# A change to a kernel

A Trainium2 kernel in raw Bass. Each change is traced through the code before it is run; then its result is given, and at the end why.

## The inputs

From the reference program:

~~~python
kernel_name = 'mk_adj_preln_d2_adj_r2_9b021c'
_drawn_inputs = setup_inputs
def setup_inputs(seed: int=0):
    np.random.seed(seed)
    _w = jnp.asarray
    def _rec_inputs():
        import jax
        import jax.numpy as jnp
        _gk = jax.random.key(seed)
        x = -0.0005207 + 1.001 * jax.random.normal(jax.random.fold_in(_gk, 1), (8192, 128), jnp.float32)
        _a = jax.random.bernoulli(jax.random.fold_in(_gk, 2), 0.00195312, (8192, 8192))
        _a = jnp.logical_or(_a, jnp.swapaxes(_a, -1, -2))
        _a = jnp.logical_or(_a, jnp.eye(8192, dtype=bool))
        adj = _a.astype(jnp.int32)
        return (x, adj)
    x, adj = _rec_inputs()
    def _L0_gnn_setup():
        import jax, jax.numpy as jnp
        import numpy as np
        N = 4096
        F_IN = 128
        F_OUT = 128
        ALPHA = 0.2
        NEG_BIG = -9000000000000000.0
        key = jax.random.key(seed)
        k1, k2, k3, k4 = jax.random.split(key, 4)
        h = jax.random.normal(k1, (N, F_IN), dtype=jnp.float32)
        adj = jax.random.randint(k2, (N, N), 0, 2, dtype=jnp.int32)
        W = jax.random.normal(k3, (F_IN, F_OUT), dtype=jnp.float32) * (1.414 / np.sqrt(F_IN))
        a = jax.random.normal(k4, (2 * F_OUT, 1), dtype=jnp.float32) * (1.414 / np.sqrt(2 * F_OUT))
        return {'h': h, 'adj': adj, 'W': W, 'a': a}
    _L0_gnn_all = _L0_gnn_setup()
    _L0_gnn_in = {k: v for k, v in _L0_gnn_all.items() if k in ('W', 'a')}
    del _L0_gnn_all
    def _L1_gnn_setup():
        import jax, jax.numpy as jnp
        import numpy as np
        N, D, H = (4096, 128, 128)
        KEEP_RATIO = 0.5
        TEMP = 1.0
        COS_EPS = 0.0001
        NEG = -9000000000000000.0
        def _cos_normalize(x):
            n = jnp.linalg.norm(x, axis=-1, keepdims=True)
            return x / jnp.maximum(n, COS_EPS)
        key = jax.random.key(seed)
        k1, k2, k3, k4 = jax.random.split(key, 4)
        features = jax.random.normal(k1, (N, D), dtype=jnp.float32)
        adj = jax.random.randint(k2, (N, N), 0, 2, dtype=jnp.int32)
        Wq = jax.random.normal(k3, (H, D), dtype=jnp.float32) * 0.001
        Wk = jax.random.normal(k4, (H, D), dtype=jnp.float32) * 0.001
        return {'features': features, 'adj': adj, 'Wq': Wq, 'Wk': Wk}
    _L1_gnn_all = _L1_gnn_setup()
    _L1_gnn_in = {k: v for k, v in _L1_gnn_all.items() if k in ('Wq', 'Wk')}
    del _L1_gnn_all
    return {'x': x, 'adj': adj, 'L0_gnn_W': _L0_gnn_in['W'], 'L0_gnn_a': _L0_gnn_in['a'], 'L1_gnn_Wq': _L1_gnn_in['Wq'], 'L1_gnn_Wk': _L1_gnn_in['Wk']}
def setup_inputs(seed=0):
    import zlib
    import numpy as np
    out = dict(_drawn_inputs(seed))
    spreads = {}
    factors = {}
    for name, (base, spread) in spreads.items():
        noise = np.random.default_rng([zlib.crc32(name.encode()), seed]).standard_normal(out[name].shape)
        drawn = base * np.exp(spread * noise) if base else spread * noise
        out[name] = jnp.asarray(drawn.astype(out[name].dtype))
    for name, factor in factors.items():
        out[name] = (out[name] * factor).astype(out[name].dtype)
    return out
~~~

## The kernel

This version passes the check below. Parts that the changes do not touch are left out, as marked.

~~~python
import numpy as np
import concourse.bass as bass
from concourse import mybir
from contextlib import ExitStack
F32, F16, I32 = mybir.dt.float32, mybir.dt.float16, mybir.dt.int32
ALU = mybir.AluOpType
ACT = mybir.ActivationFunctionType
AX = mybir.AxisListType
N, D, P = 8192, 128, 128
T = N // P
IW = 512
NI = N // IW
NJ = T // 2
STEP = 2048
RING = 4
LAG = 3
C0 = 1024
NC0 = N // C0
IT0 = C0 // P
G0 = T // (STEP // C0) // RING
IT1 = IW // P
SPREAD = 6
G1 = T // (STEP // IW) // RING
VW = D + 2
UW = 2 * D + 2
EPS = 1e-5
ALPHA = 0.2
LIFT = 30.0
EMPTY = 1e-36
COS_EPS = 1e-4
UNIT = 64.0
TINY = 1e-30
LN = ("diff", "total", "m2", "dsq", "between", "var", "rstd", "nbias")
EPI0 = ("den", "neg", "elu", "x1", "stats") + LN + ("hi", "lo")
EPI1 = ("some", "max", "recip", "scale", "keep", "kept", "y")
def graph_layers(nc, x, adj, w, wt, a, wqk, out):
    ctx = ExitStack()
    with ctx:
        def sb(name, shape, dt=F32):
            return ctx.enter_context(nc.sbuf_tensor(name, shape, dt))
        def sem(name):
            return ctx.enter_context(nc.semaphore(name))
        a_rows = nc.dram_tensor("a_rows", [T, P], F32, kind="Internal").ap()
        x1_dram = nc.dram_tensor("x1_dram", [P, N], F32, kind="Internal").ap()
        h_dram = nc.dram_tensor("h_dram", [P, N], F32, kind="Internal").ap()
        ident = sb("ident", [P, P])
# ... lines 47 to 54 left out
        ab_col = sb("ab_col", [P, 2, T])
        ab_max = sb("ab_max", [P, 2])
        ab_top = sb("ab_top", [P, 2])
        shift = sb("shift", [P, 6])
# ... lines 59 to 64 left out
        p_ring = sb("p_ring", [P, RING, STEP])
        r_ring = sb("r_ring", [P, 2, C0])
        v_buf = sb("v_buf", [P, T * VW])
        q_buf = sb("q_buf", [P, 2, N], F16)
        u_buf = sb("u_buf", [P, T, UW], F16)
        hl_buf = sb("hl_buf", [P, 2, RING, STEP], F16)
        v0 = v_buf[:, :].rearrange("p (t c) -> p t c", c=VW)
        k_buf = v_buf[:, 0:N].bitcast(F16).rearrange("p (s n) -> p s n", s=2)
        xs = q_buf[:, :, :].rearrange("p s n -> p (s n)").bitcast(F32)
        scratch = hl_buf[:, :, :, :].rearrange("p s r n -> p (s r n)").bitcast(F32)
        z_buf = scratch[:, 0:C0]
        e_buf = scratch[:, C0:2 * C0]
        h_buf = scratch[:, 2 * C0:3 * C0]
        flat = p_ring[:, :, :].rearrange("p r n -> p (r n)")
        h_ring = flat[:, 0:2 * IW].rearrange("p (r n) -> p r n", r=2)
        ht_ring = flat[:, 2 * IW:4 * IW].rearrange("p (r n) -> p r n", r=2)
        sq_buf = flat[:, 4 * IW:6 * IW]
        qk_ring = flat[:, 6 * IW:10 * IW].rearrange("p (r n) -> p r n", r=2)
        w_ext = flat[:, 10 * IW:10 * IW + VW]
        wt_sb = flat[:, 11 * IW:11 * IW + P]
        at_sb = flat[0:T, 12 * IW:12 * IW + P]
        stats1 = flat[:, 13 * IW:13 * IW + 6 * T].rearrange("p (t s) -> p t s", s=6)
        e_x1 = r_ring[:, 0, 0:IW]
        e_h = r_ring[:, 0, IW:2 * IW]
        e_t = r_ring[:, 1, 0:IW]
        e_y = r_ring[:, 1, IW:2 * IW]
        bank = ctx.enter_context(nc.psum_tensor("bank", [P, 8, 512], F32))
        s_w = sem("weights_in")
        s_x = [sem(f"x_in{i}") for i in range(4)]
# ... lines 94 to 97 left out
        s_stats = sem("ln1_statistics")
# ... lines 99 to 101 left out
        s_h1t = sem("h1t_ready")
# ... lines 103 to 105 left out
        s_ab = sem("ab_step")
        s_top = sem("ab_top_ready")
        s_exp0 = sem("factors_ready")
        s_at = sem("a_transposed")
        s_atc = sem("a_rows_copied")
        s_aw = sem("a_rows_written")
        s_rin = [sem("r_in0"), sem("r_in1")]
        s_r = sem("r_ready")
# ... lines 114 to 117 left out
        s_even = sem("even_tile_ready")
        s_p = sem("weights_ready")
        s_used = sem("weights_used")
        s_acc = sem("layer0_sums_ready")
        s_free = sem("layer0_sums_read")
# ... lines 123 to 125 left out
        s_hw = sem("h_written")
        s_hm = [sem("h_in0"), sem("h_in1")]
        s_ht = sem("ht_ready")
        s_htc = sem("ht_copied")
        s_qk = sem("qk_ready")
        s_sq = sem("squares_ready")
        s_n2 = sem("norm_step")
# ... lines 133 to 135 left out
        s_hi = sem("qk_high")
        s_lo = sem("qk_low")
# ... lines 138 to 149 left out
        def acc0(par, it):
            b, k = 3 * par + it // 3, it % 3
            return bank[:, b, k * (D + 1):(k + 1) * (D + 1)]
        def acc0_group(par, b):
            n = min(3, IT0 - 3 * b)
            return bank[:, 3 * par + b, 0:n * (D + 1)].rearrange("p (n c) -> p n c", n=n)
        def acc1(par, it):
            return bank[:, 4 + 2 * par + it // 2, (it % 2) * (D + 1):(it % 2 + 1) * (D + 1)]
        def p0(k):
            return p_ring[:, k, :].rearrange("p (b j n) -> p b j n", b=2, j=2)
        def chunks0(eng, chunk):
            chunk(0, 0)
            with eng.Fori(0, (NC0 - 2) // 2) as pair:
                chunk(2 * pair + 1, 1)
                chunk(2 * pair + 2, 0)
            chunk(NC0 - 1, 1)
# ... lines 166 to 171 left out
        SN0 = NC0 * G0
        @block.sync
        def _(sp):
            for i in range(4):
                q = slice(i * N // 4, (i + 1) * N // 4)
                sp.dma_start(xs[:, q], x[:, q]).then_inc(s_x[i], 16)
            sp.dma_start(w_ext[:, 0:D], w).then_inc(s_w, 16)
            sp.dma_start(wt_sb[:, :], wt).then_inc(s_w, 16)
            sp.dma_start(a_sb[:, :], a).then_inc(s_w, 16)
            sp.dma_start(wqk_sb[:, :], wqk).then_inc(s_w, 16)
            adj_lanes = adj.rearrange("b j p n -> p b j n")
            def load0(c, j, k):
                sp.dma_start(adj_ring[:, k, :].rearrange("p (b j n) -> p b j n", b=2, j=1),
                             adj_lanes[:, bass.ds(2 * c, 2), bass.ds(j, 1), :]).then_inc(s_adj[k], 16)
            def load1(i, j, k):
                sp.dma_start(adj_ring[:, k, :].rearrange("p (b j n) -> p b j n", b=1, j=2),
                             adj_lanes[:, bass.ds(i, 1), bass.ds(2 * j, 2), :]).then_inc(s_adj[k], 16)
            for k in range(RING):
                load0(0, k, k)
            sp.wait_ge(s_atc, 1)
            sp.dma_start(a_rows[:, :], at_sb[:, :]).then_inc(s_aw, 16)
            sp.wait_ge(s_aw, 16)
            a_flat = a_rows.rearrange("t p -> (t p)")
            def load_r(c, par):
                row = a_flat[bass.ds(c * C0, C0)].rearrange("(o n) -> o n", o=1)
                sp.dma_start(r_ring[:, par, :], row.to_broadcast([P, C0])).then_inc(s_rin[par], 16)
            load_r(0, 0)
            def chunk(c, par):
                first = isinstance(c, int) and c == 0
                last = isinstance(c, int) and c == NC0 - 1
                def group(g):
                    for k in range(RING):
                        sp.wait_ge(s_p, RING * (G0 * c + g - 1) + k + 1)
                        load0(c, RING * g + k, k)
                if not first:
                    group(0)
                if not last:
                    if not first:
                        sp.wait_ge(s_p, RING * G0 * c)
                    load_r(c + 1, 1 - par)
                with sp.Fori(0, G0 - 1) as h:
                    group(h + 1)
            chunks0(sp, chunk)
            sp.wait_ge(s_hw, 16 * (NC0 - 1))
            def load_h(g, r):
                sp.dma_start(h_ring[:, r, :], h_dram[:, bass.ds(g * IW, IW)]).then_inc(s_hm[r], 16)
            sp.wait_ge(s_used, RING * SN0)
            load_h(0, 0)
            load_h(1, 1)
            for k in range(RING):
                load1(0, k, k)
            with sp.Fori(0, NI // 2 - 2) as gg:
                for r in range(2):
                    sp.wait_ge(s_ht, 2 * gg + r + 1)
                    load_h(2 * gg + r + 2, r)
            sp.wait_ge(s_hw, 16 * NC0)
            for r in range(2):
                sp.wait_ge(s_ht, NI - 3 + r)
                load_h(NI - 2 + r, r)
            def chunk1(i, par):
                first = isinstance(i, int) and i == 0
                def group(g):
                    for k in range(RING):
                        sp.wait_ge(s_m, RING * (G1 * i + g - 1) + k + 1)
                        load1(i, RING * g + k, k)
# ... lines 237 to 242 left out
        def _(pool):
            nc.gpsimd.memset(ident[:, :], 0.0).then_inc(s_ident, 1)
            pool.wait_ge(s_ident, 1)
            nc.gpsimd.affine_select(out=ident[:, :], in_=ident[:, :], compare_op=ALU.not_equal, fill=1.0,
                                    base=0, pattern=[[-1, P]], channel_multiplier=1).then_inc(s_ident, 1)
            nc.gpsimd.memset(empty_w[:, :], EMPTY).then_inc(s_const, 1)
            nc.gpsimd.memset(u_buf[:, :, D:D + 2], 1.0).then_inc(s_const, 1)
            pool.wait_ge(s_ab, 4)
            nc.gpsimd.partition_all_reduce(ab_top[:, :], ab_max[:, :], P, bass.bass_isa.ReduceOp.max).then_inc(s_top, 1)
        @block.scalar
        def _(act):
            act.wait_ge(s_wa, 1)
            nc.scalar.activation(w_ext[:, D:VW], bank[:, 7, 0:2], ACT.Copy).then_inc(s_wa_sb, 1)
            def norm1(g, r):
                act.nop(nofuse=True)
# ... lines 258 to 262 left out
            def evac1(g, r):
                act.wait_ge(s_wh, g + 1)
                act.nop(nofuse=True)
                for b in range(2):
                    src = bank[:, 2 + 2 * r + b, 0:2 * VW].rearrange("p (n c) -> p n c", n=2)
                    ins = nc.scalar.activation(v0[:, bass.ds(4 * g + 2 * b, 2), :], src, ACT.Copy)
                ins.then_inc(s_whc, 1)
            for q in range(4):
# ... lines 271 to 277 left out
                with act.Fori(2 * q, 2 * q + (1 if q == 0 else 2)) as h:
                    for r in range(2):
                        g = 2 * h + r if q == 0 else 2 * h + r - 2
                        act.wait_ge(s_h1t, g + 1)
                        norm1(g + 2, r)
                        evac1(g, r)
            evac1(T // 4 - 2, 0)
            evac1(T // 4 - 1, 1)
            act.wait_ge(s_at, 1)
            nc.scalar.activation(at_sb[:, :], bank[0:T, 6, 0:P], ACT.Copy).then_inc(s_atc, 1)
            act.wait_ge(s_ab, 12)
            nc.scalar.activation(f_col[:, :], ab_col[:, 1, :], ACT.Exp, bias=shift[:, 2:3]).then_inc(s_exp0, 1)
            nc.scalar.activation(s_col[:, :], ab_col[:, 1, :], ACT.Exp, bias=shift[:, 3:4], scale=ALPHA).then_inc(s_exp0, 1)
            act.wait_ge(s_exp0, 2)
            nc.scalar.activation(ns_col[:, :], s_col[:, :], ACT.Copy, scale=-1.0).then_inc(s_exp0, 1)
            act.wait_ge(s_exp0, 3)
            def row_factor(c, par):
                act.wait_ge(s_rin[par], 16 * ((c - par) // 2 + 1) if isinstance(c, int) else 8 * (c - par) + 16)
                nc.scalar.activation(r_ring[:, par, :], r_ring[:, par, :], ACT.Exp, bias=shift[:, 4:5],
                                     scale=1.0 - ALPHA).then_inc(s_r, 1)
            row_factor(0, 0)
            def epilogue(c, par):
                at = lambda step: len(EPI0) * c + EPI0.index(step) + 1
                def quotient():
                    act.wait_ge(s_ev, at("den"))
                    for it in range(IT0):
                        ins = nc.scalar.activation(z_buf[:, it * P:(it + 1) * P], acc0(par, it)[:, 0:D], ACT.Copy,
                                                   scale=den[:, 0, it:it + 1])
                    ins.then_inc(s_free, 1)
                def exponential():
                    act.wait_ge(s_ev, at("neg"))
                    nc.scalar.activation(e_buf, e_buf, ACT.Exp).then_inc(s_ea, 1)
                def root():
                    act.wait_ge(s_ev, at("x1"))
                    act.dma_start(x1_dram[:, bass.ds(c * C0, C0)], xs[:, bass.ds(c * C0, C0)]).then_inc(s_x1w, 16)
                    act.wait_ge(s_ev, at("var"))
                    nc.scalar.activation(small[:, 4, 0:IT0], small[:, 3, 0:IT0], ACT.Sqrt).then_inc(s_ea, 1)
                def normalised():
                    act.wait_ge(s_ev, at("nbias"))
                    if not (isinstance(c, int) and c == 0):
                        act.wait_ge(s_hw, 16 * c)
                    act.nop(nofuse=True)
                    for it in range(IT0):
                        ins = nc.scalar.activation(h_buf[:, it * P:(it + 1) * P], xs[:, bass.ds(c * C0 + it * P, P)],
                                                   ACT.Relu, bias=nbias[:, it:it + 1], scale=rstd[:, it:it + 1])
                    ins.then_inc(s_ea, 1)
                    act.wait_ge(s_ea, 3 * c + 3)
                    act.dma_start(h_dram[:, bass.ds(c * C0, C0)], h_buf).then_inc(s_hw, 16)
                return quotient, exponential, root, normalised
            def chunk(c, par):
                first = isinstance(c, int) and c == 0
                last = isinstance(c, int) and c == NC0 - 1
                parts = {} if first else {(g + 1, 1): part for g, part in enumerate(epilogue(c - 1, 1 - par))}
                if not last:
                    parts[SPREAD - 1, 1] = lambda: row_factor(c + 1, 1 - par)
                def group(g, peeled=False):
                    for k in range(RING):
                        n = RING * (G0 * c + g) + k
                        j = 2 * (RING * g + k) + 1
                        if not (first and peeled):
                            act.wait_ge(s_used, n - RING + 1)
                            act.nop(nofuse=True)
                        dst = p0(k)[:, :, 1, :]
                        row = r_ring[:, par, :].rearrange("p (b n) -> p b n", b=2)
                        nc.scalar.activation(dst, row, ACT.Relu, bias=ns_col[:, bass.ds(j, 1)],
                                             scale=f_col[:, bass.ds(j, 1)]).then_inc(s_half, 1)
                        act.wait_ge(s_half, n + 1)
                        act.nop(nofuse=True)
                        nc.scalar.activation(dst, dst, ACT.Identity, bias=s_col[:, bass.ds(j, 1)]).then_inc(s_odd, 1)
                        if isinstance(g, int) and (g, k) in parts:
                            parts[g, k]()
                if first:
                    act.wait_ge(s_r, 1)
                else:
                    act.wait_ge(s_r, c + 1)
                for g in range(SPREAD):
                    group(g, peeled=(g == 0))
                with act.Fori(0, G0 - SPREAD) as h:
                    group(h + SPREAD)
            chunks0(act, chunk)
            quotient, exponential, ln_root, normalised = epilogue(NC0 - 1, 1)
            quotient()
            act.wait_ge(s_x1w, 16 * (NC0 - 1))
            def copy_ht(g, r):
                act.wait_ge(s_ht, g + 1)
                nc.scalar.activation(ht_ring[:, r, :], bank[:, r, :], ACT.Copy).then_inc(s_htc, 1)
            def square(g, r):
                act.wait_ge(s_qk, g + 1)
                nc.scalar.activation(sq_buf, bank[:, 2 + 2 * r:4 + 2 * r, :].rearrange("p b n -> p (b n)"),
                                     ACT.Square).then_inc(s_sq, 1)
            def high(g):
                act.wait_ge(s_qt, g + 1)
                act.nop(nofuse=True)
                nc.scalar.activation(q_buf[:, 0, bass.ds(g * IW, IW)], bank[:, 6, :], ACT.Copy).then_inc(s_hi, 1)
                nc.scalar.activation(k_buf[:, 0, bass.ds(g * IW, IW)], bank[:, 7, :], ACT.Copy).then_inc(s_hi, 1)
            def root(g):
                act.wait_ge(s_n2, 3 * g + 1)
                nc.scalar.activation(norm[:, 1, :], norm[:, 0, :], ACT.Sqrt).then_inc(s_nr, 1)
            def block_of(g, r):
                copy_ht(g + 1, r)
                act.wait_ge(s_n2, 3 * (g - 1) + 1)
                square(g, 1 - r)
                root(g)
                high(g - 1)
            copy_ht(0, 0)
            copy_ht(1, 1)
            exponential()
            square(0, 0)
            root(0)
            block_of(1, 0)
            ln_root()
            block_of(2, 1)
            normalised()
            block_of(3, 0)
            block_of(4, 1)
            act.wait_ge(s_x1w, 16 * NC0)
            with act.Fori(0, NI // 2 - 3) as gg:
                for r in range(2):
                    block_of(2 * gg + r + 5, r)
            act.wait_ge(s_n2, 3 * (NI - 2) + 1)
            square(NI - 1, 1)
            root(NI - 1)
            high(NI - 2)
            high(NI - 1)
            def exps(n, k):
                for hf in range(2):
                    act.wait_ge(s_s, 2 * n + hf + 1)
                    nc.scalar.activation(p_ring[:, k, hf * 1024:(hf + 1) * 1024],
                                         bank[:, 2 * hf:2 * hf + 2, :].rearrange("p b n -> p (b n)"), ACT.Exp,
                                         scale=1.0 / (UNIT * UNIT)).then_inc(s_e, 1)
            def high_part(n, k):
                act.wait_ge(s_m, n + 1)
# ... lines 410 to 412 left out
                def quotient():
                    act.wait_ge(s_fv, at("scale"))
                    for it in range(IT1):
                        ins = nc.scalar.activation(e_t[:, it * P:(it + 1) * P], acc1(par, it)[:, 0:D], ACT.Copy,
                                                   scale=den[:, 3, it:it + 1])
                    ins.then_inc(s_ofree, 1)
# ... lines 419 to 446 left out
        def _(dve):
            V = nc.vector
# ... lines 449 to 461 left out
            def scale_bias(lo, hi, at, done):
                V.reciprocal(rstd[:, lo:hi], small[:, 4, lo:hi]).then_inc(done, 1)
                dve.wait_ge(done, at("rstd"))
                V.scalar_tensor_tensor(nbias[:, lo:hi], small[:, 1, lo:hi], -0.5, rstd[:, lo:hi],
                                       ALU.mult, ALU.mult).then_inc(done, 1)
            def copy_h1t(g, r, start=False):
                dve.wait_ge(s_h1t, g + 1)
                if not start:
                    dve.wait_ge(s_wh, g - 1)
                V.tensor_copy(ht_ring[:, r, :], bank[:, r, :]).then_inc(s_h1c, 1)
            ln_at = lambda q: (lambda step: len(LN) * q + LN.index(step) + 1)
            def statistics(q):
                dve.wait_ge(s_x[q], 16)
                with dve.Fori(4 * q, 4 * q + 4) as g:
                    for k in range(4):
                        t = 4 * g + k
                        ins = V.bn_stats(stats1[:, bass.ds(t, 1), :].rearrange("p o s -> p (o s)"),
                                         xs[:, bass.ds(t * P, P)])
                    ins.then_inc(s_stats, 1)
                dve.wait_ge(s_stats, 4 * (q + 1))
                variance(stats1, 16 * q, 16 * q + 16, ln_at(q), s_stat)
            for q in range(4):
                statistics(q)
                dve.wait_ge(s_sd, q + 1)
                scale_bias(16 * q, 16 * q + 16, ln_at(q), s_stat)
                if q:
                    with dve.Fori(0, 2) as h:
                        for r in range(2):
                            copy_h1t(4 * q - 2 + 2 * h + r, r)
                else:
                    copy_h1t(0, 0, True)
                    copy_h1t(1, 1, True)
            copy_h1t(T // 4 - 2, 0)
            copy_h1t(T // 4 - 1, 1)
            dve.wait_ge(s_whc, T // 4)
            V.tensor_copy(ab_col[:, 0, :], v0[:, :, D]).then_inc(s_ab, 1)
            V.tensor_copy(ab_col[:, 1, :], v0[:, :, D + 1]).then_inc(s_ab, 1)
            dve.wait_ge(s_ab, 2)
            V.reduce_max(ab_max[:, 0:1], ab_col[:, 0, :], AX.X).then_inc(s_ab, 1)
            V.reduce_max(ab_max[:, 1:2], ab_col[:, 1, :], AX.X).then_inc(s_ab, 1)
            V.memset(v0[:, :, D], 1.0).then_inc(s_ab, 1)
            dve.wait_ge(s_top, 1)
            top_a, top_b = ab_top[:, 0:1], ab_top[:, 1:2]
            V.tensor_tensor(shift[:, 0:1], top_a, top_b, ALU.add).then_inc(s_ab, 1)
            V.tensor_scalar(shift[:, 2:3], top_b, -1.0, LIFT, ALU.mult, ALU.add).then_inc(s_ab, 1)
            V.tensor_scalar(shift[:, 3:4], top_b, -ALPHA, 2 * LIFT, ALU.mult, ALU.add).then_inc(s_ab, 1)
            V.tensor_scalar(shift[:, 4:5], top_b, 1.0 - ALPHA, LIFT, ALU.mult, ALU.add).then_inc(s_ab, 1)
            dve.wait_ge(s_ab, 9)
            V.tensor_scalar(shift[:, 1:2], shift[:, 0:1], 1.0 - ALPHA, 0.0, ALU.mult, ALU.max).then_inc(s_ab, 1)
            dve.wait_ge(s_ab, 10)
            V.tensor_tensor(shift[:, 3:4], shift[:, 3:4], shift[:, 1:2], ALU.subtract).then_inc(s_ab, 1)
# ... lines 513 to 555 left out
                def group(g, peeled=False):
                    for k in range(RING):
                        turn = G0 * c + g
                        n = RING * turn + k
                        j = 2 * (RING * g + k)
                        if not (first and peeled):
                            dve.wait_ge(s_used, n - RING + 1)
                        row = r_ring[:, par, :].rearrange("p (b n) -> p b n", b=2)
                        V.tensor_scalar(p0(k)[:, :, 0, :], row, f_col[:, bass.ds(j, 1)], s_col[:, bass.ds(j, 1)],
                                        ALU.mult, ALU.max).then_inc(s_even, 1)
                        dve.wait_ge(s_even, n + 1)
                        dve.wait_ge(s_odd, n + 1)
                        dve.wait_ge(s_adj[k], 16 * (turn + 1))
                        V.scalar_tensor_tensor(p_ring[:, k, :], adj_ring[:, k, :], 0.0, p_ring[:, k, :],
                                               ALU.is_gt, ALU.mult).then_inc(s_p, 1)
                        if isinstance(g, int) and (g, k) in parts:
                            parts[g, k]()
# ... lines 573 to 580 left out
            denominators, negative, residual, scales, split = epilogue(NC0 - 1, 1)
            denominators()
            negative()
            def norms(g, r):
                dve.wait_ge(s_sq, g + 1)
                V.reduce_sum(norm[:, 0, :], sq_buf.rearrange("p (v f) -> p v f", f=D), AX.X).then_inc(s_n2, 1)
            def scaled(g, r, start=False):
                dve.wait_ge(s_nr, g + 1)
                if not start:
                    dve.wait_ge(s_qt, g - 1)
                V.tensor_scalar(norm[:, 2, :], norm[:, 1, :], COS_EPS, 1.0 / UNIT, ALU.max, ALU.mult).then_inc(s_n2, 1)
                dve.wait_ge(s_n2, 3 * g + 2)
                V.reciprocal(norm[:, 3, :], norm[:, 2, :]).then_inc(s_n2, 1)
                dve.wait_ge(s_n2, 3 * g + 3)
                src = bank[:, 2 + 2 * r:4 + 2 * r, :].rearrange("p b n -> p (b n)").rearrange("p (v f) -> p v f", f=D)
                V.tensor_tensor(qk_ring[:, r, :].rearrange("p (v f) -> p v f", f=D), src,
                                norm[:, 3, :].unsqueeze(2).to_broadcast([P, 8, D]), ALU.mult).then_inc(s_qn, 1)
            def low(g):
                for i, buf in enumerate((q_buf, k_buf)):
                    dve.wait_ge(s_hi, 2 * g + i + 1)
                    at = bass.ds(g * IW, IW)
                    V.tensor_tensor(buf[:, 1, at], bank[:, 6 + i, :], buf[:, 0, at], ALU.subtract).then_inc(s_lo, 1)
            def block_of(g, r, start=False):
                norms(g, 1 - r)
                scaled(g, 1 - r, start)
                low(g - 1)
            norms(0, 0)
            scaled(0, 0, True)
            residual()
            block_of(1, 0, True)
            scales()
            block_of(2, 1)
            split()
            block_of(3, 0)
            block_of(4, 1)
            with dve.Fori(0, NI // 2 - 3) as gg:
                for r in range(2):
                    block_of(2 * gg + r + 5, r)
            norms(NI - 1, 1)
            scaled(NI - 1, 1)
            low(NI - 2)
            low(NI - 1)
            def mask(n, k, turn):
                dve.wait_ge(s_e, 2 * n + 2)
                dve.wait_ge(s_adj[k], 16 * (SN0 + turn + 1))
                V.scalar_tensor_tensor(p_ring[:, k, :], adj_ring[:, k, :], 0.0, p_ring[:, k, :],
                                       ALU.is_gt, ALU.mult).then_inc(s_m, 1)
# ... lines 628 to 680 left out
        def _(pe):
            mm = nc.tensor.matmul
            pe.wait_ge(s_w, 64)
            mm(bank[:, 7, 0:2], wt_sb[:, :], a_sb[:, :], start=True, stop=True).then_inc(s_wa, 1)
            pe.wait_ge(s_ident, 2)
            def transpose(src, r, done):
                for k in range(4):
                    f = slice(k * P, (k + 1) * P)
                    ins = nc.tensor.transpose(bank[:, r, f], src[:, r, f], ident[:, :])
                ins.then_inc(done, 1)
            def t1(g, r, start=False):
                pe.wait_ge(s_h1, g + 1)
                if not start:
                    pe.wait_ge(s_h1c, g - 1)
                transpose(h_ring, r, s_h1t)
            def project(g, r, start=False):
                pe.wait_ge(s_h1c, g + 1)
                if not start:
                    pe.wait_ge(s_whc, g - 1)
                for k in range(4):
                    ins = mm(bank[:, 2 + 2 * r + k // 2, (k % 2) * VW:(k % 2 + 1) * VW],
                             ht_ring[:, r, k * P:(k + 1) * P], w_ext[:, :], start=True, stop=True)
                ins.then_inc(s_wh, 1)
# ... lines 704 to 713 left out
                    t1(2 * gg + r + 4, r)
            project(T // 4 - 2, 0)
            project(T // 4 - 1, 1)
            pe.wait_ge(s_ab, 1)
            nc.tensor.transpose(bank[0:T, 6, 0:P], ab_col[:, 0, :], ident[:, :]).then_inc(s_at, 1)
            pe.wait_ge(s_whc, T // 4)
            pe.wait_ge(s_const, 2)
            def chunk(c, par):
                first = isinstance(c, int) and c == 0
                def group(g, peeled=False):
                    for k in range(RING):
                        pe.wait_ge(s_p, RING * (G0 * c + g) + k + 1)
                        for jj in range(2):
                            j = 2 * (RING * g + k) + jj
                            for it in range(IT0):
                                start = peeled and k == 0 and jj == 0 and it % 3 == 0
                                f = slice((it % 4) * P, (it % 4 + 1) * P)
                                ins = mm(acc0(par, it), p0(k)[:, it // 4, jj, f], v_buf[:, bass.ds(j * VW, D + 1)],
                                         start=start, stop=False, skip_group_check=True)
                        ins.then_inc(s_used, 1)
                group(0, peeled=True)
                with pe.Fori(0, G0 - 1) as h:
                    group(h + 1)
                if first:
                    pe.wait_ge(s_vsum, 1)
                for it in range(IT0):
                    ins = mm(acc0(par, it), empty_w[:, :], v_sum[:, :], start=False, stop=True, skip_group_check=True)
                ins.then_inc(s_acc, 1)
            chunks0(pe, chunk)
            def t2(g, r, start=False):
                pe.wait_ge(s_hm[r], 8 * (g - r) + 16)
                if not start:
                    pe.wait_ge(s_htc, g - 1)
                transpose(h_ring, r, s_ht)
            def qk(g, r, start=False):
                pe.wait_ge(s_htc, g + 1)
                if not start:
                    pe.wait_ge(s_qn, g - 1)
                for k in range(4):
                    ins = mm(bank[:, 2 + 2 * r + k // 2, (k % 2) * 2 * D:(k % 2 + 1) * 2 * D],
                             ht_ring[:, r, k * P:(k + 1) * P], wqk_sb[:, :], start=True, stop=True)
                ins.then_inc(s_qk, 1)
            def t3(g, r, start=False):
                pe.wait_ge(s_qn, g + 1)
                if not start:
                    pe.wait_ge(s_lo, 2 * g)
                for k in range(4):
                    for i in range(2):
                        v = (2 * k + i) * D
                        ins = nc.tensor.transpose(bank[:, 6 + i, k * P:(k + 1) * P], qk_ring[:, r, v:v + D], ident[:, :])
                ins.then_inc(s_qt, 1)
            t2(0, 0, True)
            t2(1, 1, True)
            pe.wait_ge(s_free, NC0)
            qk(0, 0, True)
            t2(2, 0)
            qk(1, 1, True)
            t3(0, 0, True)
            t2(3, 1)
            qk(2, 0)
            t3(1, 1)
            with pe.Fori(0, NI // 2 - 2) as gg:
                for r in range(2):
                    g = 2 * gg + r + 3
                    t2(g + 1, r)
                    qk(g, 1 - r)
                    t3(g - 1, r)
            qk(NI - 1, 1)
            t3(NI - 2, 0)
            t3(NI - 1, 1)
            parts = ((0, 0), (0, 1), (1, 0))
            def scores(i, g, k, start):
                n = RING * (G1 * i + g) + k
                for hf in range(2):
                    if not start:
                        pe.wait_ge(s_e, 2 * (n - 1) + hf + 1)
                    for m in range(2):
                        j = 4 * (RING * g + k) + 2 * hf + m
# ... lines 792 to 826 left out
def kernel(x, adj, L0_gnn_W, L0_gnn_a, L1_gnn_Wq, L1_gnn_Wk):
# ... lines 828 to 841 left out
    args = [nc.dram_tensor(n, v.shape, mybir.dt.from_np(v.dtype), kind="ExternalInput").ap() for n, v in arrays.items()]
    args.append(nc.dram_tensor("out", (P, N), F32, kind="ExternalOutput").ap())
# ... lines 844 to 848 left out
~~~

## The check

Each version is built for the chip and then run in the instruction-level simulator with its race detector on. The run must end, and the outputs must be finite and agree with the reference within bounds. A version can fail by a data race, a semaphore race, a deadlock, NaN or inf, wrong values, a read of memory that it has not written, or a refusal by the build. The simulator fills memory that was never written with NaN and refuses most reads of bytes that still belong to an earlier tile.

## Change 1, to the kernel above

~~~diff
--- before.py
+++ after.py
@@ -76,14 +76,14 @@
         e_buf = scratch[:, C0:2 * C0]
         h_buf = scratch[:, 2 * C0:3 * C0]
         flat = p_ring[:, :, :].rearrange("p r n -> p (r n)")
-        h_ring = flat[:, 0:2 * IW].rearrange("p (r n) -> p r n", r=2)
-        ht_ring = flat[:, 2 * IW:4 * IW].rearrange("p (r n) -> p r n", r=2)
-        sq_buf = flat[:, 4 * IW:6 * IW]
-        qk_ring = flat[:, 6 * IW:10 * IW].rearrange("p (r n) -> p r n", r=2)
-        w_ext = flat[:, 10 * IW:10 * IW + VW]
-        wt_sb = flat[:, 11 * IW:11 * IW + P]
-        at_sb = flat[0:T, 12 * IW:12 * IW + P]
-        stats1 = flat[:, 13 * IW:13 * IW + 6 * T].rearrange("p (t s) -> p t s", s=6)
+        h_ring = scratch[:, 6 * IW:8 * IW].rearrange("p (r n) -> p r n", r=2)
+        ht_ring = scratch[:, 8 * IW:10 * IW].rearrange("p (r n) -> p r n", r=2)
+        sq_buf = scratch[:, 10 * IW:12 * IW]
+        qk_ring = scratch[:, 12 * IW:16 * IW].rearrange("p (r n) -> p r n", r=2)
+        w_ext = flat[:, 0:VW]
+        wt_sb = flat[:, IW:IW + P]
+        at_sb = flat[0:T, 2 * IW:2 * IW + P]
+        stats1 = flat[:, 3 * IW:3 * IW + 6 * T].rearrange("p (t s) -> p t s", s=6)
         e_x1 = r_ring[:, 0, 0:IW]
         e_h = r_ring[:, 0, IW:2 * IW]
         e_t = r_ring[:, 1, 0:IW]
@@ -106,6 +106,7 @@
         s_ab = sem("ab_step")
         s_top = sem("ab_top_ready")
         s_exp0 = sem("factors_ready")
+        s_ab0 = sem("a_broadcast")
         s_at = sem("a_transposed")
         s_atc = sem("a_rows_copied")
         s_aw = sem("a_rows_written")
@@ -153,6 +154,12 @@
         def acc0_group(par, b):
             n = min(3, IT0 - 3 * b)
             return bank[:, 3 * par + b, 0:n * (D + 1)].rearrange("p (n c) -> p n c", n=n)
+        def ht_bank(r):
+            return bank[:, 6 + r, :]
+        def qk_banks(r):
+            return bank[:, 2 * r:2 * r + 2, :].rearrange("p b n -> p (b n)")
+        def qkt_bank(i):
+            return bank[:, 4 + i, :]
         def acc1(par, it):
             return bank[:, 4 + 2 * par + it // 2, (it % 2) * (D + 1):(it % 2 + 1) * (D + 1)]
         def p0(k):
@@ -172,13 +179,16 @@
         SN0 = NC0 * G0
         @block.sync
         def _(sp):
-            for i in range(4):
+            def load_x(i):
                 q = slice(i * N // 4, (i + 1) * N // 4)
                 sp.dma_start(xs[:, q], x[:, q]).then_inc(s_x[i], 16)
+            load_x(0)
             sp.dma_start(w_ext[:, 0:D], w).then_inc(s_w, 16)
             sp.dma_start(wt_sb[:, :], wt).then_inc(s_w, 16)
             sp.dma_start(a_sb[:, :], a).then_inc(s_w, 16)
             sp.dma_start(wqk_sb[:, :], wqk).then_inc(s_w, 16)
+            for i in range(1, 4):
+                load_x(i)
             adj_lanes = adj.rearrange("b j p n -> p b j n")
             def load0(c, j, k):
                 sp.dma_start(adj_ring[:, k, :].rearrange("p (b j n) -> p b j n", b=2, j=1),
@@ -195,7 +205,8 @@
             def load_r(c, par):
                 row = a_flat[bass.ds(c * C0, C0)].rearrange("(o n) -> o n", o=1)
                 sp.dma_start(r_ring[:, par, :], row.to_broadcast([P, C0])).then_inc(s_rin[par], 16)
-            load_r(0, 0)
+            def load_h(g, r):
+                sp.dma_start(h_ring[:, r, :], h_dram[:, bass.ds(g * IW, IW)]).then_inc(s_hm[r], 16)
             def chunk(c, par):
                 first = isinstance(c, int) and c == 0
                 last = isinstance(c, int) and c == NC0 - 1
@@ -209,16 +220,16 @@
                     if not first:
                         sp.wait_ge(s_p, RING * G0 * c)
                     load_r(c + 1, 1 - par)
-                with sp.Fori(0, G0 - 1) as h:
+                with sp.Fori(0, G0 - 2) as h:
                     group(h + 1)
+                if last:
+                    sp.wait_ge(s_hw, 16 * (NC0 - 1))
+                    load_h(0, 0)
+                    load_h(1, 1)
+                group(G0 - 1)
             chunks0(sp, chunk)
-            sp.wait_ge(s_hw, 16 * (NC0 - 1))
-            def load_h(g, r):
-                sp.dma_start(h_ring[:, r, :], h_dram[:, bass.ds(g * IW, IW)]).then_inc(s_hm[r], 16)
-            sp.wait_ge(s_used, RING * SN0)
-            load_h(0, 0)
-            load_h(1, 1)
             for k in range(RING):
+                sp.wait_ge(s_p, RING * (SN0 - 1) + k + 1)
                 load1(0, k, k)
             with sp.Fori(0, NI // 2 - 2) as gg:
                 for r in range(2):
@@ -247,7 +258,7 @@
                                     base=0, pattern=[[-1, P]], channel_multiplier=1).then_inc(s_ident, 1)
             nc.gpsimd.memset(empty_w[:, :], EMPTY).then_inc(s_const, 1)
             nc.gpsimd.memset(u_buf[:, :, D:D + 2], 1.0).then_inc(s_const, 1)
-            pool.wait_ge(s_ab, 4)
+            pool.wait_ge(s_ab, 2)
             nc.gpsimd.partition_all_reduce(ab_top[:, :], ab_max[:, :], P, bass.bass_isa.ReduceOp.max).then_inc(s_top, 1)
         @block.scalar
         def _(act):
@@ -284,7 +295,7 @@
             evac1(T // 4 - 2, 0)
             evac1(T // 4 - 1, 1)
             act.wait_ge(s_at, 1)
-            nc.scalar.activation(at_sb[:, :], bank[0:T, 6, 0:P], ACT.Copy).then_inc(s_atc, 1)
+            nc.scalar.activation(at_sb[:, :], bank[0:T, 5, 0:P], ACT.Copy).then_inc(s_atc, 1)
             act.wait_ge(s_ab, 12)
             nc.scalar.activation(f_col[:, :], ab_col[:, 1, :], ACT.Exp, bias=shift[:, 2:3]).then_inc(s_exp0, 1)
             nc.scalar.activation(s_col[:, :], ab_col[:, 1, :], ACT.Exp, bias=shift[:, 3:4], scale=ALPHA).then_inc(s_exp0, 1)
@@ -292,10 +303,12 @@
             nc.scalar.activation(ns_col[:, :], s_col[:, :], ACT.Copy, scale=-1.0).then_inc(s_exp0, 1)
             act.wait_ge(s_exp0, 3)
             def row_factor(c, par):
-                act.wait_ge(s_rin[par], 16 * ((c - par) // 2 + 1) if isinstance(c, int) else 8 * (c - par) + 16)
+                act.wait_ge(s_rin[par], 8 * c + 8 * par)
                 nc.scalar.activation(r_ring[:, par, :], r_ring[:, par, :], ACT.Exp, bias=shift[:, 4:5],
                                      scale=1.0 - ALPHA).then_inc(s_r, 1)
-            row_factor(0, 0)
+            act.wait_ge(s_ab0, 1)
+            nc.scalar.activation(r_ring[:, 0, :], bank[:, 6:8, :].rearrange("p b n -> p (b n)"), ACT.Exp,
+                                 bias=shift[:, 4:5], scale=1.0 - ALPHA).then_inc(s_r, 1)
             def epilogue(c, par):
                 at = lambda step: len(EPI0) * c + EPI0.index(step) + 1
                 def quotient():
@@ -354,48 +367,47 @@
                     group(g, peeled=(g == 0))
                 with act.Fori(0, G0 - SPREAD) as h:
                     group(h + SPREAD)
+            def copy_ht(g, r):
+                act.wait_ge(s_ht, g + 1)
+                nc.scalar.activation(ht_ring[:, r, :], ht_bank(r), ACT.Copy).then_inc(s_htc, 1)
             chunks0(act, chunk)
+            copy_ht(0, 0)
+            copy_ht(1, 1)
             quotient, exponential, ln_root, normalised = epilogue(NC0 - 1, 1)
             quotient()
             act.wait_ge(s_x1w, 16 * (NC0 - 1))
-            def copy_ht(g, r):
-                act.wait_ge(s_ht, g + 1)
-                nc.scalar.activation(ht_ring[:, r, :], bank[:, r, :], ACT.Copy).then_inc(s_htc, 1)
             def square(g, r):
                 act.wait_ge(s_qk, g + 1)
-                nc.scalar.activation(sq_buf, bank[:, 2 + 2 * r:4 + 2 * r, :].rearrange("p b n -> p (b n)"),
-                                     ACT.Square).then_inc(s_sq, 1)
+                nc.scalar.activation(sq_buf, qk_banks(r), ACT.Square).then_inc(s_sq, 1)
             def high(g):
                 act.wait_ge(s_qt, g + 1)
                 act.nop(nofuse=True)
-                nc.scalar.activation(q_buf[:, 0, bass.ds(g * IW, IW)], bank[:, 6, :], ACT.Copy).then_inc(s_hi, 1)
-                nc.scalar.activation(k_buf[:, 0, bass.ds(g * IW, IW)], bank[:, 7, :], ACT.Copy).then_inc(s_hi, 1)
+                nc.scalar.activation(q_buf[:, 0, bass.ds(g * IW, IW)], qkt_bank(0), ACT.Copy).then_inc(s_hi, 1)
+                nc.scalar.activation(k_buf[:, 0, bass.ds(g * IW, IW)], qkt_bank(1), ACT.Copy).then_inc(s_hi, 1)
             def root(g):
                 act.wait_ge(s_n2, 3 * g + 1)
                 nc.scalar.activation(norm[:, 1, :], norm[:, 0, :], ACT.Sqrt).then_inc(s_nr, 1)
-            def block_of(g, r):
-                copy_ht(g + 1, r)
-                act.wait_ge(s_n2, 3 * (g - 1) + 1)
-                square(g, 1 - r)
+            def block_of(g, r, head=False):
                 root(g)
-                high(g - 1)
-            copy_ht(0, 0)
-            copy_ht(1, 1)
+                square(g + 1, 1 - r)
+                copy_ht(g + 2, r)
+                if not head:
+                    high(g - 1)
+            square(0, 0)
             exponential()
-            square(0, 0)
-            root(0)
-            block_of(1, 0)
+            block_of(0, 0, head=True)
             ln_root()
-            block_of(2, 1)
+            block_of(1, 1)
+            block_of(2, 0)
             normalised()
-            block_of(3, 0)
-            block_of(4, 1)
+            block_of(3, 1)
             act.wait_ge(s_x1w, 16 * NC0)
             with act.Fori(0, NI // 2 - 3) as gg:
                 for r in range(2):
-                    block_of(2 * gg + r + 5, r)
-            act.wait_ge(s_n2, 3 * (NI - 2) + 1)
+                    block_of(2 * gg + r + 4, r)
+            root(NI - 2)
             square(NI - 1, 1)
+            high(NI - 3)
             root(NI - 1)
             high(NI - 2)
             high(NI - 1)
@@ -469,36 +481,42 @@
                 if not start:
                     dve.wait_ge(s_wh, g - 1)
                 V.tensor_copy(ht_ring[:, r, :], bank[:, r, :]).then_inc(s_h1c, 1)
+            TG = T // 4
             ln_at = lambda q: (lambda step: len(LN) * q + LN.index(step) + 1)
-            def statistics(q):
-                dve.wait_ge(s_x[q], 16)
-                with dve.Fori(4 * q, 4 * q + 4) as g:
-                    for k in range(4):
-                        t = 4 * g + k
-                        ins = V.bn_stats(stats1[:, bass.ds(t, 1), :].rearrange("p o s -> p (o s)"),
-                                         xs[:, bass.ds(t * P, P)])
-                    ins.then_inc(s_stats, 1)
+            def statistics(g):
+                if g >= TG:
+                    return
+                if g % 4 == 0:
+                    dve.wait_ge(s_x[g // 4], 16)
+                for t in range(4 * g, 4 * g + 4):
+                    ins = V.bn_stats(stats1[:, t, :], xs[:, t * P:(t + 1) * P])
+                ins.then_inc(s_stats, 1)
+            def quarter_variance(q):
                 dve.wait_ge(s_stats, 4 * (q + 1))
                 variance(stats1, 16 * q, 16 * q + 16, ln_at(q), s_stat)
-            for q in range(4):
-                statistics(q)
+            def quarter_scales(q):
                 dve.wait_ge(s_sd, q + 1)
                 scale_bias(16 * q, 16 * q + 16, ln_at(q), s_stat)
-                if q:
-                    with dve.Fori(0, 2) as h:
-                        for r in range(2):
-                            copy_h1t(4 * q - 2 + 2 * h + r, r)
-                else:
-                    copy_h1t(0, 0, True)
-                    copy_h1t(1, 1, True)
-            copy_h1t(T // 4 - 2, 0)
-            copy_h1t(T // 4 - 1, 1)
+            for g in range(4):
+                statistics(g)
+            quarter_variance(0)
+            statistics(4)
+            quarter_scales(0)
+            statistics(5)
+            for q in range(4):
+                for g in range(4 * q, 4 * q + 4):
+                    copy_h1t(g, g % 2, start=(g < 2))
+                    if g % 4 == 2 and q < 3:
+                        quarter_scales(q + 1)
+                    statistics(g + 6)
+                    if g % 4 == 1 and q < 3:
+                        quarter_variance(q + 1)
             dve.wait_ge(s_whc, T // 4)
+            V.reduce_max(ab_max[:, 0:1], v0[:, :, D], AX.X).then_inc(s_ab, 1)
+            V.reduce_max(ab_max[:, 1:2], v0[:, :, D + 1], AX.X).then_inc(s_ab, 1)
             V.tensor_copy(ab_col[:, 0, :], v0[:, :, D]).then_inc(s_ab, 1)
             V.tensor_copy(ab_col[:, 1, :], v0[:, :, D + 1]).then_inc(s_ab, 1)
-            dve.wait_ge(s_ab, 2)
-            V.reduce_max(ab_max[:, 0:1], ab_col[:, 0, :], AX.X).then_inc(s_ab, 1)
-            V.reduce_max(ab_max[:, 1:2], ab_col[:, 1, :], AX.X).then_inc(s_ab, 1)
+            dve.wait_ge(s_ab, 4)
             V.memset(v0[:, :, D], 1.0).then_inc(s_ab, 1)
             dve.wait_ge(s_top, 1)
             top_a, top_b = ab_top[:, 0:1], ab_top[:, 1:2]
@@ -581,7 +599,7 @@
             denominators, negative, residual, scales, split = epilogue(NC0 - 1, 1)
             denominators()
             negative()
-            def norms(g, r):
+            def norms(g):
                 dve.wait_ge(s_sq, g + 1)
                 V.reduce_sum(norm[:, 0, :], sq_buf.rearrange("p (v f) -> p v f", f=D), AX.X).then_inc(s_n2, 1)
             def scaled(g, r, start=False):
@@ -592,32 +610,29 @@
                 dve.wait_ge(s_n2, 3 * g + 2)
                 V.reciprocal(norm[:, 3, :], norm[:, 2, :]).then_inc(s_n2, 1)
                 dve.wait_ge(s_n2, 3 * g + 3)
-                src = bank[:, 2 + 2 * r:4 + 2 * r, :].rearrange("p b n -> p (b n)").rearrange("p (v f) -> p v f", f=D)
+                src = qk_banks(r).rearrange("p (v f) -> p v f", f=D)
                 V.tensor_tensor(qk_ring[:, r, :].rearrange("p (v f) -> p v f", f=D), src,
                                 norm[:, 3, :].unsqueeze(2).to_broadcast([P, 8, D]), ALU.mult).then_inc(s_qn, 1)
             def low(g):
                 for i, buf in enumerate((q_buf, k_buf)):
                     dve.wait_ge(s_hi, 2 * g + i + 1)
                     at = bass.ds(g * IW, IW)
-                    V.tensor_tensor(buf[:, 1, at], bank[:, 6 + i, :], buf[:, 0, at], ALU.subtract).then_inc(s_lo, 1)
-            def block_of(g, r, start=False):
-                norms(g, 1 - r)
-                scaled(g, 1 - r, start)
-                low(g - 1)
-            norms(0, 0)
-            scaled(0, 0, True)
+                    V.tensor_tensor(buf[:, 1, at], qkt_bank(i), buf[:, 0, at], ALU.subtract).then_inc(s_lo, 1)
+            def block_of(g, r, head=False):
+                norms(g)
+                if not head:
+                    low(g - 2)
+                scaled(g, r, start=head)
+            block_of(0, 0, head=True)
             residual()
-            block_of(1, 0, True)
+            block_of(1, 1, head=True)
             scales()
-            block_of(2, 1)
+            block_of(2, 0)
             split()
-            block_of(3, 0)
-            block_of(4, 1)
-            with dve.Fori(0, NI // 2 - 3) as gg:
+            block_of(3, 1)
+            with dve.Fori(0, NI // 2 - 2) as gg:
                 for r in range(2):
-                    block_of(2 * gg + r + 5, r)
-            norms(NI - 1, 1)
-            scaled(NI - 1, 1)
+                    block_of(2 * gg + r + 4, r)
             low(NI - 2)
             low(NI - 1)
             def mask(n, k, turn):
@@ -683,16 +698,16 @@
             pe.wait_ge(s_w, 64)
             mm(bank[:, 7, 0:2], wt_sb[:, :], a_sb[:, :], start=True, stop=True).then_inc(s_wa, 1)
             pe.wait_ge(s_ident, 2)
-            def transpose(src, r, done):
+            def transpose(dst, src, done):
                 for k in range(4):
                     f = slice(k * P, (k + 1) * P)
-                    ins = nc.tensor.transpose(bank[:, r, f], src[:, r, f], ident[:, :])
+                    ins = nc.tensor.transpose(dst[:, f], src[:, f], ident[:, :])
                 ins.then_inc(done, 1)
             def t1(g, r, start=False):
                 pe.wait_ge(s_h1, g + 1)
                 if not start:
                     pe.wait_ge(s_h1c, g - 1)
-                transpose(h_ring, r, s_h1t)
+                transpose(bank[:, r, :], h_ring[:, r, :], s_h1t)
             def project(g, r, start=False):
                 pe.wait_ge(s_h1c, g + 1)
                 if not start:
@@ -714,10 +729,19 @@
                     t1(2 * gg + r + 4, r)
             project(T // 4 - 2, 0)
             project(T // 4 - 1, 1)
-            pe.wait_ge(s_ab, 1)
-            nc.tensor.transpose(bank[0:T, 6, 0:P], ab_col[:, 0, :], ident[:, :]).then_inc(s_at, 1)
+            pe.wait_ge(s_ab, 3)
+            for t in range(IT0):
+                ins = nc.tensor.transpose(bank[:, 6 + t // 4, (t % 4) * P:(t % 4 + 1) * P],
+                                          ab_col[:, 0, t:t + 1].to_broadcast([P, P]), ident[:, :])
+            ins.then_inc(s_ab0, 1)
+            nc.tensor.transpose(bank[0:T, 5, 0:P], ab_col[:, 0, :], ident[:, :]).then_inc(s_at, 1)
             pe.wait_ge(s_whc, T // 4)
             pe.wait_ge(s_const, 2)
+            def t2(g, r, start=False):
+                pe.wait_ge(s_hm[r], 8 * (g - r) + 16)
+                if not start:
+                    pe.wait_ge(s_htc, g - 1)
+                transpose(ht_bank(r), h_ring[:, r, :], s_ht)
             def chunk(c, par):
                 first = isinstance(c, int) and c == 0
                 def group(g, peeled=False):
@@ -732,25 +756,24 @@
                                          start=start, stop=False, skip_group_check=True)
                         ins.then_inc(s_used, 1)
                 group(0, peeled=True)
-                with pe.Fori(0, G0 - 1) as h:
+                with pe.Fori(0, G0 - 2) as h:
                     group(h + 1)
+                if isinstance(c, int) and c == NC0 - 1:
+                    t2(0, 0, True)
+                    t2(1, 1, True)
+                group(G0 - 1)
                 if first:
                     pe.wait_ge(s_vsum, 1)
                 for it in range(IT0):
                     ins = mm(acc0(par, it), empty_w[:, :], v_sum[:, :], start=False, stop=True, skip_group_check=True)
                 ins.then_inc(s_acc, 1)
             chunks0(pe, chunk)
-            def t2(g, r, start=False):
-                pe.wait_ge(s_hm[r], 8 * (g - r) + 16)
-                if not start:
-                    pe.wait_ge(s_htc, g - 1)
-                transpose(h_ring, r, s_ht)
             def qk(g, r, start=False):
                 pe.wait_ge(s_htc, g + 1)
                 if not start:
                     pe.wait_ge(s_qn, g - 1)
                 for k in range(4):
-                    ins = mm(bank[:, 2 + 2 * r + k // 2, (k % 2) * 2 * D:(k % 2 + 1) * 2 * D],
+                    ins = mm(qk_banks(r)[:, k * 2 * D:(k + 1) * 2 * D],
                              ht_ring[:, r, k * P:(k + 1) * P], wqk_sb[:, :], start=True, stop=True)
                 ins.then_inc(s_qk, 1)
             def t3(g, r, start=False):
@@ -760,24 +783,22 @@
                 for k in range(4):
                     for i in range(2):
                         v = (2 * k + i) * D
-                        ins = nc.tensor.transpose(bank[:, 6 + i, k * P:(k + 1) * P], qk_ring[:, r, v:v + D], ident[:, :])
+                        ins = nc.tensor.transpose(qkt_bank(i)[:, k * P:(k + 1) * P], qk_ring[:, r, v:v + D], ident[:, :])
                 ins.then_inc(s_qt, 1)
-            t2(0, 0, True)
-            t2(1, 1, True)
-            pe.wait_ge(s_free, NC0)
             qk(0, 0, True)
             t2(2, 0)
+            pe.wait_ge(s_free, NC0)
             qk(1, 1, True)
+            t2(3, 1)
             t3(0, 0, True)
-            t2(3, 1)
-            qk(2, 0)
-            t3(1, 1)
             with pe.Fori(0, NI // 2 - 2) as gg:
                 for r in range(2):
-                    g = 2 * gg + r + 3
-                    t2(g + 1, r)
-                    qk(g, 1 - r)
-                    t3(g - 1, r)
+                    g = 2 * gg + r + 2
+                    qk(g, r)
+                    t2(g + 2, r)
+                    t3(g - 1, 1 - r)
+            qk(NI - 2, 0)
+            t3(NI - 3, 1)
             qk(NI - 1, 1)
             t3(NI - 2, 0)
             t3(NI - 1, 1)
~~~

### Trace

1. Hunks in order.
 - Aliases: `h_ring`, `ht_ring`, `sq_buf`, `qk_ring` move from `flat` (p_ring) to `scratch` (hl_buf) columns 3072 to 8191. `w_ext`, `wt_sb`, `at_sb`, `stats1` move to `flat` columns 0, 512, 1024, 1536.
 - New semaphore `s_ab0`; helpers `ht_bank` (banks 6, 7), `qk_banks` (0 to 3), `qkt_bank` (4, 5).
 - SP: x loads are reordered, `load_r(0, 0)` goes, `load_h(0)` and `load_h(1)` move into the last chunk, and `load1` waits per slot.
 - Pool: waits `s_ab` 2 instead of 4.
 - ACT: `at_sb` is copied from bank 5; the first row factor comes from banks 6 and 7; `row_factor` counts change; `copy_ht` and `block_of` are reordered.
 - DVE: statistics are interleaved; maxima read `v0` directly; norm blocks are reordered.
 - PE: eight broadcast transposes into banks 6 and 7, the a transpose into bank 5, `t2(0)` and `t2(1)` before the last group, a new qk/t2/t3 order.

2. Sizes of the aliases. hl_buf holds 2*4*2048 = 16384 F16, so scratch has 8192 F32 columns. `z_buf`, `e_buf`, `h_buf` take 0 to 3071; the new rings run 3072–4095, 4096–5119, 5120–6143, 6144–8191. They meet end to end without overlap. In p_ring, slot 0 is columns 0 to 2047, so all four small buffers now lie in slot 0.

3. Do late ring reads clash with layer 1's hl_buf? `high_part` waits `act.wait_ge(s_m, n + 1)`; the mask waits `s_e`, exps wait `s_s`, and the scores come after `t3(NI - 1, 1)` on PE, whose matmuls complete in program order. That closes it for qk_ring.

4. The moved `load_h`. Constants: G0 = 64/2/4 = 8, NC0 = 8. In c = 7, SP issues groups 0 to 6, then waits `s_hw` 112. The seventh h store comes from `normalised` of chunk 6, placed at (4, 1) on ACT. It needs group 4, not group 7, so there is no cycle. h blocks 0 and 1 are columns 0 to 1023 of h_dram, written by chunk 0. Blocks 14 and 15 still follow `sp.wait_ge(s_hw, 16 * NC0)`.

5. `row_factor` counts. `load_r` now runs for c = 1 to 7. The wait `8 * c + 8 * par` gives c=1, par=1: 16; c=2, par=0: 16; c=3: 32; c=6, par=0: 48; c=7, par=1: 64. Each equals 16 times the loads on that semaphore.

6. The broadcast. For t = 0 to 7, the operand `ab_col[:, 0, t:t + 1].to_broadcast([P, P])` holds a[p, t] in every column; its transpose gives each output row a[p, t] at column t*128+p. That is a_flat order, and 8*128 = 1024 columns fill banks 6 and 7. `pe.wait_ge(s_ab, 3)` follows the two maxima and the first copy on DVE's FIFO queue. Bank 5 was used by `project`, but DVE waited `s_whc` 16 before any `s_ab` increment. The Trainium skill does not say whether a zero-step stationary operand is legal.

7. s_ab counts: maxima 1 and 2, copies 3 and 4, memset 5, shifts 6 to 9, `dve.wait_ge(s_ab, 9)`, then 10. Pool's wait of 2 covers both maxima. The memset of `v0[:, :, D]` follows `dve.wait_ge(s_ab, 4)`, so all readers of the column are done.

8. What went with `load_r(0, 0)`? The old chain was: ACT writes at_sb, `s_atc`; SP stores with `sp.dma_start(a_rows[:, :], at_sb[:, :]).then_inc(s_aw, 16)`; SP waits `s_aw` 16; load_r; ACT waits `s_rin[0]`; `s_r` 1. Everything behind `s_r` was therefore behind the end of the DMA's read of at_sb. Now `s_r` 1 comes from `act.wait_ge(s_ab0, 1)` and an Exp out of PSUM. `s_ab0` is incremented by PE, which knows nothing of `s_aw`. Is at_sb still protected?

9. Bytes: at_sb is `flat[0:T, 2 * IW:2 * IW + P]`, partitions 0 to 63, columns 1024 to 1151. Slot 0 under `p0(0)` is (b, j, n) with strides 1024, 512, 1, so columns 1024 to 1535 are b=1, j=0. The DVE even write `V.tensor_scalar(p0(k)[:, :, 0, :], row, ...)` at c=0, g=0, k=0 covers b=1, j=0, and therefore all of at_sb.

10. What does that write wait for? Under `if not (first and peeled)` the `s_used` wait is presumably absent for the first turn, as the peeled call itself is in a left-out line; no use has happened then in any case. The operands `row`, `f_col` and `s_col` need `s_r` and `s_exp0`, both ACT increments. ACT waited `s_at`, `s_ab` 12, `s_exp0`, `s_ab0`; none descends from `s_aw`. `dve.wait_ge(s_adj[k], ...)` stands after the even write, and the adj loads were issued before the at_sb DMA, so they say nothing of it. `s_aw` is consumed only by `sp.wait_ge(s_aw, 16)`, whose first effect is `load_r(1, 1)`, met by ACT only through `row_factor(1, 1)` at (5, 1), well after the first turn.

11. Can the DMA be counted complete for another reason? The Trainium skill's DMA page says only the full completion increment shows that the data has landed, and that a fixed cost of about 2 µs rides on each transfer. The at_sb transfer is issued beside x and adjacency traffic. ACT's work after the copy is a few exponentials. Finding: the DMA's read of at_sb and DVE's write of slot 0 are ordered by no semaphore in the printed lines. Lines 513 to 555 and 573 to 580 of the layer 0 code are left out, but no hunk adds a wait on `s_aw` there.

12. Remaining places. `w_ext`, `wt_sb` and `stats1` also lie in slot 0; their last readers precede `s_whc` 16 or `s_ab`, so they close. For the norm pipeline at g = 5: PE qk(5) waits `s_qn` 4 (scaled(3)), then t2(7), then t3(4), which waits `s_qn` 5 and `s_lo` 8 (low(3)). DVE block 5 does norms(5), low(3), scaled(5), the latter waiting `s_qt` 4 (t3(3)). ACT block 5 does root(5), square(6), copy_ht(7), high(4). low(3) needs high(3), which stands in ACT block 4. No cycle shows.

13. Rewrites inside that pipeline. square(g+1) overwrites `sq_buf` after root(g) has seen `s_n2` 3g+1, so norms(g) has read it. copy_ht(g+2) overwrites ht_ring slot r after square(g+1) has seen qk(g+1), thus qk(g) on PE. qk(0) takes banks 0 and 1, last read by chunk 6's epilogue, behind later `s_p` waits. qk(1) takes bank 3 only after `pe.wait_ge(s_free, NC0)`.

14. Statistics order. quarter_variance(1) follows statistics(7), so `s_stats` is 8 as waited; variance(1) follows scales(0), so the `s_stat` numbering of len(LN) per quarter holds. copy_h1t(2) needs norm1(2), which uses quarter 0 only. No deadlock appears.

15. Forecast. The one fault found is the lost order between the DMA out of at_sb and the first even write of p_ring slot 0. It exists on every schedule as a missing edge, and comes early in layer 0, whatever the values turn out to be. A data race is expected; the left-out DVE waits and the unproven broadcast transpose operand are the remaining doubt.

Verdict before the run: it fails with a data race (chance of passing: 12 in 100).

### Result

The version failed with a data race.

~~~text
RaceCondition: Single-core race (core 0)
WRITE(p_ring) without proper synchronization with prior op READ(p_ring) that updates a_rows_written to 16, but this WRITE only waited on a_rows_written >= 0. The prior op is SDMA packets on HWDGE queue of SP (qSPDynamicHW) engines 0,1,2,3,4,5,6,7,8,9,10,11,12,13,14,15 (#12 on engine 0).
Prior Instruction I-65 :  SP DMACopy wait:S[a_rows_copied]>=1 out=[dt.float32@a_rows_set:[[128, 64], [1, 128]]] in=[dt.float32@p_ring_set+1024:[[8192, 64], [1, 128]]] queue=qSPDynamicHW mode=Copy oob_is_err=True cce_op=AluOpType.bypass single_packet=False ant_dge_precooked=False  update:S[a_rows_written]+=16
Current Instruction I-4065 : DVE TensorScalarPtr wait:S[factors_ready]>=3 out=[dt.float32@p_ring_set:[[8192, 128], [1024, 2], [1, 512]]] in=[dt.float32@r_ring_set:[[2048, 128], [1, 1024]], dt.float32@f_col_set:[[64, 128], [1, 1]], dt.float32@s_col_set:[[64, 128], [1, 1]]] op0=AluOpType.mult reverse0=False op1=AluOpType.max reverse1=False apply_transpose=False is_tensor_scalar_addr=False is_scalar_tensor_tensor=False is_tensor_tensor_scan=False negate_second_output=False  update:S[even_tile_ready]++1
~~~

## Trying a fix

Steps 8 to 11 found it. I-65 is the SP store reading `at_sb` at `p_ring` column 1024, the only DMA raising `a_rows_written` by 16; I-4065 is the first DVE even write. With `load_r(0, 0)` gone, DVE must take that count itself.

~~~diff
--- before.py
+++ after.py
@@ -579,4 +579,6 @@
                         if not (first and peeled):
                             dve.wait_ge(s_used, n - RING + 1)
+                        elif k == 0:
+                            dve.wait_ge(s_aw, 16)
                         row = r_ring[:, par, :].rearrange("p (b n) -> p b n", b=2)
                         V.tensor_scalar(p0(k)[:, :, 0, :], row, f_col[:, bass.ds(j, 1)], s_col[:, bass.ds(j, 1)],
~~~

The wait stands directly before the only first-turn write that covers `at_sb`; ACT's odd writes of slot 0 miss columns 1024 to 1151. No cycle arises: `s_aw` needs `s_atc`, `s_at` and `s_ab` 3, all earlier than this DVE write, and 16 is its final count. The peeled call is likely made for group 0. The norm pipeline recounts clean, but it has not run this far, so a hidden fault or a left-out line remains the risk. Chance of passing: 77 in 100.

The patched version passed the check.

The run confirms that the added wait closes the race and that layer 0, the norm pipeline and layer 1 then finish within bounds; the patched version was not run on a chip. The patch cures the fault; it holds DVE's first even write, and the DVE work behind it, until the store has ended. "DVE must take that count itself" is too strong: an ACT wait on `s_aw` before its first `s_r` increment would also do, provided that DVE waits for `s_r` before it reads `r_ring`, which a left-out line must hold. "the only first-turn write that covers `at_sb`" is false: DVE's mask write of `p_ring[:, k, :]` covers it too, later in DVE's order. The forecast guessed at the left-out peeled call.

## Why change 1 failed

Before the change, the first row factor waited `s_rin[0]`, which SP's load raised after `sp.wait_ge(s_aw, 16)`, so `s_r` 1 implied that the store had ended. `at_sb` then stood at column 6144, the start of slot 3, which DVE's even write also covers in the first turn. The move only brought the conflict forward from slot 3 to slot 0; the dropped chain alone takes the order away.

The rule is the one on the Trainium skill's DMA page: only the full increment of 16 shows completion. A chip could store overwritten values into `a_rows`, corrupting later row factors; not run.

The trace in hindsight. The forecast was right. Steps 8 to 10 decided it: the dropped chain through `s_aw`, the overlap of columns 1024 to 1151 with 1024 to 1535, and the missing edge.

A clause of step 11 is false: it has the `at_sb` transfer issued beside x traffic. `at_sb` is copied after `s_whc` 16, which needs all four x loads to have landed, so of the two only adjacency loads can still be under way. The finding does not rest on it.

Recounted: G0 = 8, the `s_rin` counts 16, 16, 32, 48 and 64, and `s_ab` 1 to 10 hold. Step 10 presumed that the left-out call of `group` on DVE is peeled; the pass of the patched version agrees, since its added wait exists only in such a call.

The patched version settles step 6's doubt about the broadcast transpose operand as far as build and simulator go, and shows that the norm pipeline of steps 12 and 13 and the statistics order of step 14 run there. Step 11's remark on timing was not needed.

To carry over. When a change removes a DMA load whose completion wait also ordered an earlier store, look for another chain of waits from the store's semaphore to every later writer of the store's source bytes, whether or not the buffer has moved.
